# A change to a kernel

A Trainium2 kernel in raw Bass. Each change is traced through the code before it is run; then its result is given, and at the end why.

## The inputs

From the reference program:

~~~python
kernel_name = 'mk_adaln_ffn_d2_seqx_r4_e2e80c'
~~~

The reference program's inputs, by name, type and shape:

~~~text
x: float32 [32, 64, 1024]
cond_512: float32 [32, 128]
L0_cond_weights: float32 [4, 64, 64, 3]
L0_cond_biases: float32 [4, 64]
L0_cond_mod_w: float32 [4, 64, 128]
L0_cond_mod_b: float32 [4, 64]
L0_ffn_A: float32 [64, 16, 1024]
L0_ffn_B: float32 [64, 1024, 16]
L0_ffn_Wr: float32 [64, 1024]
L1_cond_weights: float32 [4, 64, 64, 3]
L1_cond_biases: float32 [4, 64]
L1_cond_mod_w: float32 [4, 64, 128]
L1_cond_mod_b: float32 [4, 64]
L1_ffn_qweight: int32 [128, 1024]
L1_ffn_scales: float32 [1024, 1]
L1_ffn_zeros: float32 [1024, 1]
L1_ffn_bias: float32 [1024]
~~~

## The kernel

This version passes the check below. Parts that the changes do not touch are left out, as marked.

~~~python
from contextlib import ExitStack
import numpy as np
import concourse.bass as bass
import concourse.mybir as mybir
F32 = mybir.dt.float32
F32R = mybir.dt.float32r
I32 = mybir.dt.int32
ALU = mybir.AluOpType
ACT = mybir.ActivationFunctionType
AX = mybir.AxisListType
class Buffers:
    pass
B, C, D = 32, 64, 1024
STYLE = 128
P = 128
NPAIR = B // 2
H = D // 2
DOWN_PAIRS, R_PAIRS, E_PAIRS = 3, 4, 4
NE, RANK = 64, 16
KR = NE * RANK
GROUPS = ((0, 384), (384, 768), (768, NE + KR))
ONES, QCOLS = 2, 342
KT = D // P
TAPS = 3
LAYERS = 4
SCALE = 1.0 / float(np.sqrt(C * TAPS ** 2))
# ... lines 27 to 32 left out
def program(nc, t):
    with ExitStack() as outer:
        def sem(name):
            return outer.enter_context(nc.semaphore(name))
        def tensor(stack, name, shape, dt):
            return stack.enter_context(nc.sbuf_tensor(name, shape, dt))
        conv_ps = [outer.enter_context(nc.psum_tensor(f"conv_ps{i}", [P, 512], F32)) for i in range(2)]
        fold_ps = [outer.enter_context(nc.psum_tensor(f"fold_ps{i}", [P, 512], F32)) for i in range(2)]
        prod_ps = [outer.enter_context(nc.psum_tensor(f"prod_ps{i}", [P, 512], F32)) for i in range(2)]
# ... lines 42 to 44 left out
        w1_hi, w1_lo = tensor(outer, "w1_hi", [P, 2, P], F32R), tensor(outer, "w1_lo", [P, 2, P], F32R)
        fold3_hi, fold3_lo = tensor(outer, "fold3_hi", [P, 2, P], F32R), tensor(outer, "fold3_lo", [P, 2, P], F32R)
        fold2_hi, fold2_lo = tensor(outer, "fold2_hi", [P, 6 * C], F32R), tensor(outer, "fold2_lo", [P, 6 * C], F32R)
        down_T = tensor(outer, "down_T", [P, DOWN_PAIRS, C], F32)
        style_tab = tensor(outer, "style_tab", [P, LAYERS, B], F32)
        demod_tab = tensor(outer, "demod_tab", [P, LAYERS, B], F32)
        scale1, bias1, scale2, scale3, bias4 = [tensor(outer, n, [P, B], F32) for n in ("scale1", "bias1", "scale2", "scale3", "bias4")]
        cond_edge = tensor(outer, "cond_edge", [P, 2, B], F32)
        x_in = [tensor(outer, f"x_in{a}", [P, H + 1], F32) for a in range(2)]
        x_scratch = nc.dram_tensor("x_after_first", [NPAIR, P, D], F32, kind="Internal").ap()
        S = Buffers()
        S.link = sem("link")
        S.edges_clear = sem("edges_clear")
        S.edges_loaded = sem("edges_loaded")
        S.edges_copied = sem("edges_copied")
        S.ident_ready = sem("ident_ready")
        S.eps_ready = sem("eps_ready")
        S.pool_link = sem("pool_link")
        S.style_loaded, S.taps_loaded, S.cols_loaded = sem("style_loaded"), sem("taps_loaded"), sem("cols_loaded")
        S.w1_loaded, S.f3_loaded, S.w2_loaded = sem("w1_loaded"), sem("f3_loaded"), sem("w2_loaded")
        S.down_loaded, S.up_loaded, S.turn_loaded = sem("down_loaded"), sem("up_loaded"), sem("turn_loaded")
        S.down_blurred, S.up_blurred, S.turn_blurred = sem("down_blurred"), sem("up_blurred"), sem("turn_blurred")
        S.hi = {g: sem(f"hi_{g}") for g in ("w1", "f3", "f2", "turn", "w2", "down")}
        S.lo = {g: sem(f"lo_{g}") for g in ("w1", "f3", "f2", "turn", "w2", "down")}
        S.down_ready = sem("down_ready")
        S.scale3_ready = sem("scale3_ready")
        S.a_hi_ready, S.a_lo_ready = sem("a_hi_ready"), sem("a_lo_ready")
        S.style_done = sem("style_done")
        S.style_sq_ready = sem("style_sq_ready")
# ... lines 74 to 79 stand in the diff
        S.tables_ready = sem("tables_ready")
        S.inner_done = sem("inner_done")
        S.inner_ready = sem("inner_ready")
        S.root_ready = sem("root_ready")
        S.bias4_ready = sem("bias4_ready")
        S.edge_ready = sem("edge_ready")
        S.edge_done = sem("edge_done")
        S.edges_done = sem("edges_done")
        S.fold3_done = sem("fold3_done")
        S.fold_in_hi = sem("fold_in_hi")
        S.fold_in_ready = sem("fold_in_ready")
        S.fold3_ready = sem("fold3_ready")
        S.fold2_done = sem("fold2_done")
        S.fold3_hi = sem("fold3_hi")
        S.fold2_ready = sem("fold2_ready")
        S.fold2_lo = sem("fold2_lo")
        S.cond_done = sem("cond_done")
        S.cond_out = sem("cond_out")
        S.fold2_hi = sem("fold2_hi")
        S.xin_loaded0 = sem("xin_loaded0")
        S.xin_loaded1 = sem("xin_loaded1")
        S.layer1_done = sem("layer1_done")
        S.xin_hi = sem("xin_hi")
        S.xin_split = sem("xin_split")
        S.cond_ready = sem("cond_ready")
        S.layer1_scaled = sem("layer1_scaled")
        S.layer1_hi = sem("layer1_hi")
        S.layer1_ready = sem("layer1_ready")
        S.turned = sem("turned")
        S.xt_hi = sem("xt_hi")
        S.xt_ready = sem("xt_ready")
        S.x1_ready = sem("x1_ready")
        S.hidden_done = sem("hidden_done")
        S.gated = sem("gated")
        S.gated_turned = sem("gated_turned")
        S.hgt_ready = sem("hgt_ready")
        S.out_done = sem("out_done")
        S.top_max = sem("top_max")
        S.exp_ready = sem("exp_ready")
        S.hgt_hi = sem("hgt_hi")
        S.tail = sem("tail")
        S.res_loaded = sem("res_loaded")
        S.slot_loaded = [sem(f"slot_loaded{k}") for k in range(SLOTS)]
        S.rowsum_read = sem("rowsum_read")
        S.zeros_added = sem("zeros_added")
        S.biased = sem("biased")
        S.y_ready = sem("y_ready")
        S.x1_stored = sem("x1_stored")
        S.quant_loaded = sem("quant_loaded")
        S.consts_loaded = sem("consts_loaded")
        S.ident_clear = sem("ident_clear")
        S.ones_ready = sem("ones_ready")
        S.y_stored = sem("y_stored")
        S.last_stored = sem("last_stored")
        S.quant_ready = sem("quant_ready")
        S.nibble_ready = sem("nibble_ready")
        S.b_hi_ready = sem("b_hi_ready")
        S.b_lo_ready = sem("b_lo_ready")
        S.a_loaded = [sem(f"a_loaded{k}") for k in range(KT)]
        S.b_loaded = [sem(f"b_loaded{k}") for k in range(KT)]
        x_pairs, out_pairs = t["x"], t["out"]
        def low(out, whole, hi):
            return nc.vector.tensor_tensor(out, whole, hi.bitcast(F32), ALU.subtract)
        link_count = [0]
        def link(v, ins):
            link_count[0] += 1
            ins.then_inc(S.link, 1)
            v.wait_ge(S.link, link_count[0])
# ... lines 148 to 158 left out
        def setup_inputs(stack, L, s):
            T = lambda n, s: tensor(stack, f"L{L}_{n}", s, F32)
# ... lines 161 to 166 left out
        def setup_kept(stack, L, s):
            T = lambda n, s: tensor(stack, f"L{L}_{n}", s, F32)
# ... lines 169 to 172 left out
        def setup_down(stack, L, s):
            T = lambda n, s: tensor(stack, f"L{L}_{n}", s, F32)
            s.down_three = T("down_three", [P, 4, C])
            s.down_raw, s.down_sum = T("down_raw", [P, 4, C]), T("down_sum", [P, 2, C])
        def setup_up(stack, L, s):
            T = lambda n, s: tensor(stack, f"L{L}_{n}", s, F32)
            s.up_sum, s.up = T("up_sum", [P, 2, C]), T("up", [P, 6, C])
            s.style_sq = T("style_sq", [P, LAYERS, B])
            s.var, s.root, s.newton = T("var", [P, LAYERS * B]), T("root", [P, LAYERS * B]), T("newton", [P, LAYERS * B])
        def setup_turn(stack, L, s):
            T = lambda n, s: tensor(stack, f"L{L}_{n}", s, F32)
            if not L:
                s.three = T("three", [P, P])
            s.turn_raw, s.turn_out, s.turn_in = T("turn_raw", [P, 11, C]), T("turn_out", [P, 8, C]), T("turn_in", [P, 8, C])
# ... lines 187 to 196 stand in the diff
                s.edge[i], s.edge_hi[i], s.edge_lo[i] = T(f"side{i}", [P, 2, n, B]), T(f"side_hi{i}", [P, 2, n, B], F32R), T(f"side_lo{i}", [P, 2, n, B], F32R)
                s.edge[i + 2], s.edge_hi[i + 2], s.edge_lo[i + 2] = s.edge[i], s.edge_hi[i], s.edge_lo[i]
            s.scaled = T("side_scaled", [P, 2, 3, B])
        mod_b = lambda s, l: s.cols[:, l:l + 1]
        bias_of = lambda s, l: s.cols[:, LAYERS + l:LAYERS + l + 1]
        def first_loads(sp, L, s):
            sp.dma_start(s.head[:, :], t[f"L{L}_head"]).then_inc(S.style_loaded, 16)
            sp.dma_start(s.taps[:, :, :, :], t[f"L{L}_taps"]).then_inc(S.taps_loaded, 16)
            sp.dma_start(s.w1_raw[:, :], t[f"L{L}_w1"]).then_inc(S.w1_loaded, 16)
        def edge_weight_loads(sp, L, s):
            sp.dma_start(s.turn_raw[:, 3:8, :], t[f"L{L}_turn"]).then_inc(S.turn_loaded, 16)
            sp.dma_start(s.w2_raw[:, :], t[f"L{L}_w2"]).then_inc(S.w2_loaded, 16)
        def edge_loads(sp, s, samples):
            src = x_scratch.rearrange("p (two c) (f j) -> c (p two) f j", two=2, f=2)[:, samples, :, :]
# ... lines 211 to 216 left out
        def edge_copies(v, s, bufs):
            v.wait_ge(S.x1_ready, 2 * NPAIR + 1)
            v.wait_ge(S.edges_clear, 1)
            for two in range(2):
                n = B - 2 + two
                rows = bufs.res[two * C:(two + 1) * C, :].rearrange("c (f j) -> c f j", f=2)
# ... lines 223 to 229 left out
        def style_tensor(pe, L, s):
            pe.wait_ge(S.style_loaded, 16 * (L + 1))
# ... lines 232 to 234 left out
        def squares_tensor(pe, L, s):
            pe.wait_ge(S.style_sq_ready, L + 1)
# ... lines 237 to 239 left out
            last.then_inc(S.squares_done, 1)
        def inner_tensor(pe, L, s, step):
# ... lines 242 to 267 stand in the diff
            nc.scalar.activation(down_T[:, :, :], s.down[:, 1:4, :], ACT.Identity).then_inc(S.down_ready, 1)
        def act_root(act, L, s):
            act.wait_ge(S.squares_done, L + 1)
            if L == 0:
# ... lines 272 to 278 stand in the diff
                pe.wait_ge(S.ident_ready, 1)
                pe.wait_ge(S.three_ready, 1)
                steps = [(s.three, s.down_raw[:, 0:2, :], 0), (s.three, s.down_raw[:, 2:4, :], 1), (ident, s.down_raw[:, 1:2, :], 0),
# ... lines 282 to 291 stand in the diff
                n = blocks.shape[1]
# ... lines 293 to 311 stand in the diff
            for n, two in enumerate((slice(0, 4, 3), slice(2, 0, -1))):
# ... lines 313 to 327 stand in the diff
        pool_links = [0]
        def pool_link(pool, ins):
# ... lines 330 to 368 left out
        def sums_vector(v, L, s):
# ... lines 370 to 375 left out
            end = LAYERS + 2 if L else LAYERS
# ... lines 377 to 416 left out
        def inner_vector(v, L, s, step):
            V = nc.vector
            v.wait_ge(S.inner_done, 2 * L + step + 1)
            if step == 0:
                link(v, V.tensor_tensor(s.inner[:, :], inner_ps[L][:, 0:B], scale3[:, :], ALU.mult))
                V.scalar_tensor_tensor(out=s.inner[:, :], in0=s.inner[:, :], scalar=SCALE, in1=s.bias3[:, :], op0=ALU.mult, op1=ALU.add).then_inc(S.inner_ready, 1)
            else:
                link(v, V.scalar_tensor_tensor(out=bias4[:, :], in0=inner_ps[L][:, B:2 * B], scalar=SCALE, in1=demod_tab[:, 3, :], op0=ALU.mult, op1=ALU.mult))
                V.tensor_scalar(bias4[:, :], bias4[:, :], bias_of(s, 3), None, ALU.add).then_inc(S.bias4_ready, 1)
        def edge_tensor(pe, L, s, layer):
            flat = lambda ap: ap.rearrange("p s j b -> p s (j b)")
# ... lines 428 to 434 stand in the diff
                for m in range(2):
                    last = products(sides(prod_ps[m], 2), (2 * m, 2 * m + 1), tiles(s.turn_hi), tiles(s.turn_lo), part(s.edge_hi, 1, 2), part(s.edge_lo, 1, 2))
            elif layer == 2:
                last = products(sides(prod_ps[0], 3), (0, 1), tiles(s.w2_hi), tiles(s.w2_lo), part(s.edge_hi, 2, 3), part(s.edge_lo, 2, 3))
            else:
                for side in range(2):
                    one = lambda w: (lambda i: w[3][:, side, i, :])
                    last = products(prod_ps[1][:, side * B:(side + 1) * B], (2 + side, 1 + side, side), windows(s.down_hi), windows(s.down_lo), one(s.edge_hi), one(s.edge_lo))
            last.then_inc(S.edge_done, 1)
        def edge_vector(v, L, s, step):
            V = nc.vector
            lo_half, hi_half = slice(0, C), slice(C, P)
            def wide(tab, like, rows=slice(0, P)):
                return tab[rows, :].unsqueeze(1).broadcast_to([rows.stop - rows.start, like, B])
# ... lines 449 to 519 left out
        def act_fold_start(act, c, bufs, first=False):
            if first:
                act.wait_ge(S.scale3_ready, bufs.first_sample // B + 1)
                act.wait_ge(S.down_ready, bufs.first_sample // B + 1)
            if not first or bufs.first_sample:
                act.wait_ge(S.fold3_done, c)
                act.nop(nofuse=True)
            for a in range(2):
                nc.scalar.activation(bufs.v_hi[:, :, a, :], down_T[:, :, :], ACT.Identity, scale=at(scale3, c, a, bufs)).then_inc(S.fold_in_hi, 1)
# ... lines 529 to 533 left out
        def pe_fold3(pe, c, bufs, first=False):
# ... lines 535 to 548 left out
        def act_fold3(act, c, bufs, first=False):
# ... lines 550 to 563 left out
        def pe_fold2(pe, c, bufs, first=False):
            pe.wait_ge(S.fold3_ready, 2 * c + 2)
            if first:
                pe.wait_ge(S.lo["f2"], bufs.first_sample // B + 1)
            if not first or bufs.first_sample:
                pe.wait_ge(S.fold2_hi, 2 * c)
                pe.wait_ge(S.fold2_ready, c)
            for n, (tile, m, block) in enumerate(FOLD2):
                out = fold_ps[1][:, block * P:(block + 2) * P]
                for i, (w, r) in enumerate(((fold2_hi, bufs.r_hi), (fold2_hi, bufs.r_lo), (fold2_lo, bufs.r_hi))):
                    last = nc.tensor.matmul(out, windows(w)(tile), r[:, m:R_PAIRS:2, :, :], start=(n == 0 and i == 0),
                                            stop=(n == len(FOLD2) - 1 and i == 2), skip_group_check=True)
            last.then_inc(S.fold2_done, 1)
        def act_fold2(act, c, bufs, first=False):
# ... lines 578 to 596 left out
        def act_split(act, c, a, bufs, first=False):
# ... lines 598 to 604 left out
        def dve_split(v, c, a, bufs, first=False):
# ... lines 606 to 613 left out
        def pe_layer1(pe, c, a, bufs, first=False):
# ... lines 615 to 621 left out
        def act_layer1(act, c, a, bufs):
            act.wait_ge(S.layer1_done, 2 * c + a + 1)
            act.nop(nofuse=True)
            ps, hi = conv_ps[a], bufs.h_hi[a]
            nc.scalar.activation(ps[:, :], ps[:, :], ACT.Identity, bias=at(bias1, c, a, bufs), scale=at(scale1, c, a, bufs)).then_inc(S.layer1_scaled, 1)
            act.wait_ge(S.layer1_scaled, 2 * c + a + 1)
            nc.scalar.activation(hi[0:C, 1:H + 1], ps[0:C, :], ACT.Identity)
            nc.scalar.activation(hi[C:P, 2:H + 2], ps[C:P, :], ACT.Identity).then_inc(S.layer1_hi, 1)
# ... lines 630 to 640 left out
        def act_cond(act, c, a, bufs):
            act.wait_ge(S.cond_done, 2 * c + a + 1)
            act.nop(nofuse=True)
            nc.scalar.activation(bufs.cond[:, a, 1:H - 1], conv_ps[a][:, 1:H - 1], ACT.Identity, bias=at(bias4, c, a, bufs),
                                 scale=at(demod_tab[:, LAYERS - 1, :], c, a, bufs)).then_inc(S.cond_out, 1)
# ... lines 646 to 658 left out
        def pe_turn(pe, f, bufs, packed):
            for a in range(2):
                pe.wait_ge(S.cond_ready, 2 * f + a + 1)
                for j in range(4):
                    cols = slice(j, H, 4) if packed else slice(j * P, (j + 1) * P)
                    last = nc.tensor.transpose(turn_ps[a][:, j * P:(j + 1) * P], bufs.cond[:, a, cols], ident[:, :])
                last.then_inc(S.turned, 1)
        def act_turn(act, f, bufs):
            for a in range(2):
                act.wait_ge(S.turned, 2 * f + a + 1)
                nc.scalar.activation(bufs.xt_hi[:, :, a * C:(a + 1) * C], turn_ps[a][:, :].rearrange("p (k o) -> p k o", k=KT),
                                     ACT.Identity).then_inc(S.xt_hi, 1)
        def dve_turn(v, f, bufs):
            for a in range(2):
                v.wait_ge(S.xt_hi, 2 * f + a + 1)
# ... lines 674 to 690 stand in the diff
            for k in range(KT):
                if n == 0:
                    pe.wait_ge(S.a_lo_ready, k + 1)
                last = nc.tensor.matmul(out, bufs.xt_hi[:, k, :], bufs.a_lo[:, k, cols], start=False, stop=(k == KT - 1))
            last.then_inc(S.hidden_done, 1)
        def pe_hidden(pe, f, n, bufs):
# ... lines 697 to 699 left out
            cols = slice(*GROUPS[n])
# ... lines 701 to 712 left out
        def pe_adapter_out_hi(pe, f, bufs, n):
            pe.wait_ge(S.hgt_ready, 2 * f + 2)
            cols = slice(n * 512, (n + 1) * 512)
# ... lines 716 to 720 left out
        def pe_adapter_out_lo(pe, f, bufs, n):
            cols = slice(n * 512, (n + 1) * 512)
# ... lines 723 to 727 left out
        def pe_adapter_out(pe, f, bufs, n):
            pe.wait_ge(S.hgt_ready, 2 * f + 2)
            cols = slice(n * 512, (n + 1) * 512)
# ... lines 731 to 786 left out
        def pe_quant(pe, f, n, bufs, apart=False):
# ... lines 788 to 797 left out
        def dve_second_residual(v, f, bufs, apart=False, last=False):
# ... lines 799 to 821 left out
        set0, set1 = Buffers(), Buffers()
        conv = Buffers()
        conv_buffers(conv)
        level0 = ExitStack()
        buf0 = level_buffers(conv, 0)
        T0 = lambda n, s, d=F32: tensor(level0, n, s, d)
        buf0.a_hi = T0("a_hi", [P, KT, NE + KR], F32R)
        with ExitStack() as stage:
            a_raw = tensor(stage, "a_raw", [P, KT, NE + KR], F32)
        buf0.a_lo = T0("a_lo", [P, KT, NE + KR], F32R)
        buf0.scores, buf0.rest, buf0.rest2 = T0("scores", [P, NE]), T0("rest", [P, NE]), T0("rest2", [P, NE])
        buf0.chosen = buf0.rest
        buf0.gate_exp, buf0.gate, buf0.top = T0("gate_exp", [P, NE]), T0("gate", [P, NE]), T0("top", [P, 2 * 8])
        buf0.neg_max, buf0.norm = T0("neg_max", [P, 1]), T0("norm", [P, 3])
        buf0.cond = T0("cond0", [P, 2, H])
# ... lines 837 to 840 left out
        buf0.b_hi = T0("b_hi", [P, KT, D], F32R)
# ... lines 842 to 848 left out
        buf0.b_lo = T0("b_lo", [P, KT, D], F32R)
        buf0.xt, buf0.res = T0("xt0", [P, KT, 2, P], F32R), T0("res0", [P, D])
        buf0.xt_hi, buf0.xt_lo = buf0.xt[:, :, 0, :], buf0.xt[:, :, 1, :]
        setup_inputs(level0, 1, set1)
        setup_kept(level0, 1, set1)
        buf0.gated = buf0.cond[:, :, :].rearrange("p a h -> p (a h)")
# ... lines 855 to 879 left out
        def act_a(act, first, end):
            act_chunks(act, first, end, S.a_loaded, a_raw, buf0.a_hi, S.a_hi_ready)
        def act_b(act, first, end):
            act_chunks(act, first, end, S.b_loaded, b_raw, buf0.b_hi, S.b_hi_ready)
        def dve_a(v, first, end):
            for k in range(first, end):
                v.wait_ge(S.a_hi_ready, k + 1)
                low(buf0.a_lo[:, k, :], a_raw[:, k, :], buf0.a_hi[:, k, :]).then_inc(S.a_lo_ready, 1)
        def dve_b(v, first, end):
            for k in range(first, end):
                v.wait_ge(S.b_hi_ready, k + 1)
                low(buf0.b_lo[:, k, :], b_raw[:, k, :], buf0.b_hi[:, k, :]).then_inc(S.b_lo_ready, 1)
        def dve_nibbles(v, first, end):
            for k in range(first, end):
                if k >= 2:
                    v.wait_ge(S.quant_ready, k - 1)
                nc.vector.tensor_scalar(nibble[k % 2][:, :], packed[:, :], 4 * k, 15, ALU.logical_shift_right, ALU.bitwise_and).then_inc(S.nibble_ready, 1)
        def act_nibbles(act, first, end):
# ... lines 898 to 930 stand in the diff
            first_loads(sp, 1, set1)
            sp.dma_start(set1.f3_raw[:, :], t["L1_f3"]).then_inc(S.f3_loaded, 16)
            sp.dma_start(set1.cols[:, :], t["L1_cols"]).then_inc(S.cols_loaded, 16)
            with sp.Fori(1, NPAIR - 1) as i:
                sp.wait_ge(S.xin_split, 2 * i + 2)
                sp_load(sp, i + 1, True)
            sp.wait_ge(S.xin_split, 2 * NPAIR)
# ... lines 938 to 940 left out
            sp.dma_start(set1.down_raw[:, :, :], t["L1_down"]).then_inc(S.down_loaded, 16)
            sp.dma_start(set1.up[:, 1:5, :], t["L1_up"]).then_inc(S.up_loaded, 16)
# ... lines 943 to 960 left out
            for n in range(3):
                cols = slice(max(n * QCOLS, ONES) - ONES, (n + 1) * QCOLS - ONES)
                sp.wait_ge(S.y_ready, NPAIR + n)
                sp.dma_start(out_pairs[NPAIR - 1][:, cols], buf1[(END - 1) % SLOTS].res[:, cols]).then_inc(S.last_stored, 16)
            sp.wait_ge(S.last_stored, 48)
        @block.gpsimd
        def _(pool):
# ... lines 968 to 970 left out
            nc.gpsimd.affine_select(out=ident[:, :], in_=ident[:, :], compare_op=ALU.not_equal, fill=1.0, base=0,
                                    pattern=[[-1, P]], channel_multiplier=1).then_inc(S.ident_ready, 1)
# ... lines 973 to 982 stand in the diff
                pool.dma_start(x_scratch[i], buf0.res[:, :]).then_inc(S.x1_stored, 16)
                pool.wait_ge(S.x1_stored, 16 * i + 16)
                pool.dma_start(buf0.res[:, :], x_pairs[i + 1]).then_inc(S.res_loaded, 16)
# ... lines 986 to 1031 left out
            pool.wait_ge(S.y_stored, 16 * (NPAIR - 1))
        @block.tensor
        def _(pe):
# ... lines 1035 to 1067 stand in the diff
                    pe_turn(pe, i, buf0, False)
                    pe_layer1(pe, c, 1, conv)
                    pe_fold3(pe, c, conv, second)
                    pe_hidden(pe, i, 0, buf0)
                    pe_fold2(pe, c, conv, second)
# ... lines 1073 to 1181 left out
        def _(act):
            def edge_tiles(L, s):
                act.wait_ge(S.turn_blurred, L + 1)
                tile_hi(L, s, "turn")
                act.wait_ge(S.w2_loaded, 16 * (L + 1))
                tile_hi(L, s, "w2")
                tile_hi(L, s, "down")
            def ready(L):
                act.wait_ge(S.bias4_ready, L + 1)
                act.wait_ge(S.edges_done, L + 1)
            def split(c, bufs, first=False):
                for a in range(2):
                    act_split(act, c, a, bufs, first)
# ... lines 1195 to 1239 stand in the diff
                    act_fold2(act, c, conv)
                    act_exp(act, i, buf0)
                    act_b(act, 4, KT)
                else:
                    act_turn(act, i, buf0)
                    act_layer1(act, c, 0, conv)
# ... lines 1246 to 1266 left out
            tile_hi(1, set1, "w1")
            act.wait_ge(S.f3_loaded, 32)
            tile_hi(1, set1, "f3")
# ... lines 1270 to 1277 left out
            tile_hi(1, set1, "f2")
# ... lines 1279 to 1354 left out
        def _(v):
            v.sem_inc(S.x1_ready, 1)
            v.sem_inc(S.rowsum_read, 1)
            for a in range(2):
                nc.vector.memset(x_in[a][0:C, H:H + 1], 0.0)
                pads = nc.vector.memset(x_in[a][C:P, 0:1], 0.0)
            pads.then_inc(S.pads_ready, 1)
            def split(c, bufs, first=False):
# ... lines 1363 to 1405 stand in the diff
                    dve_layer1(v, c, 0, conv)
                    dve_fold3(v, c, conv)
# ... lines 1408 to 1533 left out
    head = np.concatenate([cond.T] + [twice(mod_w[l].T) for l in range(LAYERS)], axis=1)
    cols = np.concatenate([twice(mod_b).T, twice(biases).T], axis=1)
# ... lines 1536 to 1552 left out
    sides = lambda first, last: np.stack([np.concatenate(first, axis=2), np.concatenate(last, axis=2)], axis=1).transpose(2, 1, 0, 3)
    out["x_edge"] = np.concatenate([sides([even[:, :, 0:4]], [even[:, :, H - 3:H], pad]),
                                    sides([pad, odd[:, :, 0:3]], [odd[:, :, H - 4:H]])], axis=0)
    for L in range(2):
        g = [a[f"L{L}_cond_{n}"] for n in ("weights", "biases", "mod_w", "mod_b")]
        out.update({f"L{L}_{n}": v for n, v in level_arrays(a["cond_512"], *g).items()})
    rows = lambda m: m.reshape(m.shape[0], KT // 2, P, 2).transpose(2, 1, 3, 0).reshape(P, KT, m.shape[0])
# ... lines 1560 to 1580 left out
~~~

## The check

Each version is built for the chip and then run in the instruction-level simulator with its race detector on. The run must end, and the outputs must be finite and agree with the reference within bounds. A version can fail by a data race, a semaphore race, a deadlock, NaN or inf, wrong values, a read of memory that it has not written, or a refusal by the build. The simulator fills memory that was never written with NaN and refuses most reads of bytes that still belong to an earlier tile.

## Change 1, to the kernel above

~~~diff
--- before.py
+++ after.py
@@ -74,6 +74,8 @@
         S.style_tab_ready = sem("style_tab_ready")
         S.pads_ready = sem("pads_ready")
         S.tiles_cleared = sem("tiles_cleared")
+        S.sides_cleared = sem("sides_cleared")
+        S.down_wide = sem("down_wide")
         S.three_ready = sem("three_ready")
         S.head_blurred = {g: sem(f"head_blurred_{g}") for g in ("down", "f2", "turn")}
         S.squares_done = sem("squares_done")
@@ -187,10 +189,14 @@
         def setup_edges(stack, L, s):
             T = lambda n, s, d=F32: tensor(stack, f"L{L}_{n}", s, d)
             s.w2_raw, s.turn = T("w2_raw", [P, 2 * P]), T("turn", [P, 8, C])
+            s.x_edge = T("x_edge", [P, 2, B, 4])
+            if not L:
+                s.edge = [T("side0", [P, 2, 4, B]), T("side1", [P, 2, 3, B]), T("side2", [P, 2, 4, B])]
+                s.scaled, s.turned = T("side_scaled", [P, 2, 3, B]), T("side_turned", [P, 2, 2, 2, B])
+                return
             s.w2_hi, s.w2_lo = T("w2_hi", [P, 2, P], F32R), T("w2_lo", [P, 2, P], F32R)
             s.turn_hi, s.turn_lo = T("turn_hi", [P, 4, P], F32R), T("turn_lo", [P, 4, P], F32R)
             s.down_hi, s.down_lo = T("down_hi", [P, 5 * C], F32R), T("down_lo", [P, 5 * C], F32R)
-            s.x_edge = T("x_edge", [P, 2, B, 4])
             s.edge, s.edge_hi, s.edge_lo = [None] * 4, [None] * 4, [None] * 4
             for i in range(2):
                 n = 4 - i
@@ -242,26 +248,32 @@
             pe.wait_ge(S.inner_ready, 2 * L + step + 1)
             nc.tensor.matmul(inner_ps[L][:, step * B:(step + 1) * B], s.wsum_T[:, LAYERS + step].rearrange("i two o -> i (two o)"),
                              (s.bias2, s.inner)[step][0:C, :], start=True, stop=True).then_inc(S.inner_done, 1)
+        FOLD_GROUPS = ("w1", "f3", "f2")
         TURN_TILES = ((4, 7), (0, 3), (6, 5), (2, 1))
         flat2 = lambda w: w[:, :, :].rearrange("p q m -> p (q m)")
         def tile_group(s, group):
-            return {"w1": (flat2(w1_hi), flat2(w1_lo), s.w1_raw[:, :]),
-                    "f3": (flat2(fold3_hi), flat2(fold3_lo), s.f3_raw[:, :]),
-                    "w2": (flat2(s.w2_hi), flat2(s.w2_lo), s.w2_raw[:, :]),
-                    "f2": (fold2_hi[:, :], fold2_lo[:, :], flat2(s.up)),
-                    "turn": (flat2(s.turn_hi), flat2(s.turn_lo), flat2(s.turn)),
-                    "down": (s.down_hi[:, :], s.down_lo[:, :], flat2(s.down))}[group]
+            if group == "w1":
+                return flat2(w1_hi), flat2(w1_lo), s.w1_raw[:, :]
+            if group == "f3":
+                return flat2(fold3_hi), flat2(fold3_lo), s.f3_raw[:, :]
+            if group == "f2":
+                return fold2_hi[:, :], fold2_lo[:, :], flat2(s.up)
+            if group == "w2":
+                return flat2(s.w2_hi), flat2(s.w2_lo), s.w2_raw[:, :]
+            if group == "turn":
+                return flat2(s.turn_hi), flat2(s.turn_lo), flat2(s.turn)
+            return s.down_hi[:, :], s.down_lo[:, :], flat2(s.down)
         def tile_hi(L, s, group):
             hi, _, raw = tile_group(s, group)
             scale = SCALE if group in ("w1", "f3", "w2") else 1.0
             nc.scalar.activation(hi, raw, ACT.Identity, scale=scale).then_inc(S.hi[group], 1)
         def raw_lo(v, L, s, group):
             hi, lo, raw = tile_group(s, group)
-            v.wait_ge(S.hi[group], L + 1)
+            v.wait_ge(S.hi[group], L + 1 if group in FOLD_GROUPS else L)
             nc.vector.scalar_tensor_tensor(out=lo, in0=raw, scalar=SCALE, in1=hi.bitcast(F32), op0=ALU.mult, op1=ALU.subtract).then_inc(S.lo[group], 1)
         def blurred_lo(pool, L, s, group):
             hi, lo, blurred = tile_group(s, group)
-            pool.wait_ge(S.hi[group], L + 1)
+            pool.wait_ge(S.hi[group], L + 1 if group in FOLD_GROUPS else L)
             nc.gpsimd.tensor_tensor(lo, blurred, hi.bitcast(F32), ALU.subtract).then_inc(S.lo[group], 1)
         def act_down(act, L, s):
             act.wait_ge(S.down_blurred, L)
@@ -272,7 +284,7 @@
                 act.wait_ge(S.eps_ready, 1)
             nc.scalar.activation(s.root[:, :], tables_ps[L][:, 256:256 + LAYERS * B], ACT.Sqrt, bias=eps_col[:, 0:1],
                                  scale=SCALE * SCALE).then_inc(S.root_ready, 1)
-        head_ps = {"down": fold_ps[1], "f2": prod_ps[1], "turn": prod_ps[1]}
+        head_ps = {"down": fold_ps[1][:, 0:3 * C], "f2": fold_ps[1][:, 3 * C:7 * C], "turn": prod_ps[1]}
         def head_blur(pe, s, group):
             if group == "down":
                 pe.wait_ge(S.down_loaded, 16)
@@ -282,10 +294,10 @@
                          (ident, s.down_raw[:, 0:1, :], 1), (ident, s.down_raw[:, 3:4, :], 1), (ident, s.down_raw[:, 2:3, :], 2)]
             elif group == "f2":
                 pe.wait_ge(S.up_loaded, 16)
+                pe.wait_ge(S.down_ready, 1)
                 steps = [(ident, s.up[:, 1:5, :], 0), (s.three, s.up[:, 1:3, :], 1), (s.three, s.up[:, 3:5, :], 1)]
             else:
                 pe.wait_ge(S.turn_loaded, 16)
-                pe.wait_ge(S.lo["f2"], 1)
                 raw = s.turn_raw[:, 3:8, :]
                 steps = [(ident, raw, 0), (s.three, raw, 1), (s.three, raw, 2), (ident, raw, 3)]
             for i, (w, blocks, first) in enumerate(steps):
@@ -293,19 +305,9 @@
                 last = nc.tensor.matmul(head_ps[group][:, first * C:(first + n) * C], w[:, :], blocks.rearrange("p q c -> p (q c)"),
                                         start=(i == 0), stop=(i == len(steps) - 1), skip_group_check=True)
             last.then_inc(S.head_blurred[group], 1)
-        def head_tile(s, group):
-            return {"f2": (fold2_hi[:, C:5 * C], fold2_lo[:, C:5 * C], head_ps["f2"][:, 0:4 * C], SCALE / 4),
-                    "turn": (flat2(s.turn_hi), flat2(s.turn_lo), flat2(s.turn), 1.0),
-                    "down": (s.down_hi[:, C:4 * C], s.down_lo[:, C:4 * C], flat2(down_T), 1.0)}[group]
-        def head_hi(act, s, group):
-            hi, _, whole, scale = head_tile(s, group)
-            if group == "down":
-                act.wait_ge(S.down_ready, 1)
-            elif group == "turn":
-                act.wait_ge(S.turn_blurred, 1)
-            else:
-                act.wait_ge(S.head_blurred[group], 1)
-            nc.scalar.activation(hi, whole, ACT.Identity, scale=scale).then_inc(S.hi[group], 1)
+        def head_hi(act, s):
+            act.wait_ge(S.head_blurred["f2"], 1)
+            nc.scalar.activation(fold2_hi[:, C:5 * C], head_ps["f2"][:, 0:4 * C], ACT.Identity, scale=SCALE / 4).then_inc(S.hi["f2"], 1)
         def head_turn(act, s):
             act.wait_ge(S.head_blurred["turn"], 1)
             blocks = head_ps["turn"][:, :].rearrange("p (h j c) -> p h j c", h=2, j=4)
@@ -313,15 +315,81 @@
                 last = nc.scalar.activation(s.turn[:, 4 * n:4 * n + 4, :].rearrange("p (h j) c -> p h j c", h=2), blocks[:, ::-1, two, :],
                                             ACT.Identity, scale=SCALE / 4)
             last.then_inc(S.turn_blurred, 1)
-        def head_lo(v, s, group):
-            v.wait_ge(S.hi[group], 1)
+        def head_wide(act, s):
+            act.wait_ge(S.down_ready, 1)
+            nc.scalar.activation(s.down[:, 1:4, :], down_T[:, :, :], ACT.Identity).then_inc(S.down_wide, 1)
+        def head_lo(v, s):
+            v.wait_ge(S.hi["f2"], 1)
             v.wait_ge(S.tiles_cleared, 1)
-            hi, lo, whole, scale = head_tile(s, group)
-            if scale == 1.0:
-                last = low(lo, whole, hi)
+            nc.vector.scalar_tensor_tensor(out=fold2_lo[:, C:5 * C], in0=head_ps["f2"][:, 0:4 * C], scalar=SCALE / 4, in1=fold2_hi[:, C:5 * C].bitcast(F32),
+                                           op0=ALU.mult, op1=ALU.subtract).then_inc(S.lo["f2"], 1)
+        def head_edge_tensor(pe, s, layer):
+            sides = lambda ps, j: ps[:, 0:2 * j * B].rearrange("p (s j) -> p s j", s=2)
+            part = lambda k, i, j: s.edge[k][:, :, i:i + j, :].rearrange("p s j b -> p s (j b)")
+            def sums(out, stationary, moving):
+                n = len(stationary)
+                for i in range(n):
+                    last = nc.tensor.matmul(out, stationary[i], moving[i], start=(i == 0), stop=(i == n - 1))
+                return last
+            pe.wait_ge(S.edge_ready, layer + 1)
+            if layer in (0, 2):
+                if layer:
+                    pe.wait_ge(S.w2_loaded, 16)
+                raw = s.w2_raw if layer else s.w1_raw
+                last = sums(sides(prod_ps[0], 3), [raw[:, i * P:(i + 1) * P] for i in range(2)], [part(layer, i, 3) for i in range(2)])
+            elif layer == 1:
+                pe.wait_ge(S.turn_blurred, 1)
+                w = s.turn[:, :, :].rearrange("p q c -> p (q c)")
+                for m in range(2):
+                    last = sums(sides(prod_ps[m], 2), [w[:, (2 * m + i) * P:(2 * m + i + 1) * P] for i in range(2)], [part(1, i, 2) for i in range(2)])
             else:
-                last = nc.vector.scalar_tensor_tensor(out=lo, in0=whole, scalar=scale, in1=hi.bitcast(F32), op0=ALU.mult, op1=ALU.subtract)
-            last.then_inc(S.lo[group], 1)
+                pe.wait_ge(S.down_wide, 1)
+                w = s.down[:, :, :].rearrange("p q c -> p (q c)")
+                for side in range(2):
+                    last = sums(prod_ps[1][:, side * B:(side + 1) * B], [w[:, q * C:q * C + P] for q in (2 + side, 1 + side, side)],
+                                [s.edge[1][:, side, i, :] for i in range(3)])
+            last.then_inc(S.edge_done, 1)
+        def head_edge_vector(v, s, step):
+            V = nc.vector
+            lo_half, hi_half = slice(0, C), slice(C, P)
+            def wide(tab, like, rows=slice(0, P)):
+                return tab[rows, :].unsqueeze(1).broadcast_to([rows.stop - rows.start, like, B])
+            six = lambda ap: ap[:, :, :, :].rearrange("p s j b -> p (s j) b")
+            blocks = lambda ps, n: ps[:, 0:n * B].rearrange("p (j b) -> p j b", b=B)
+            if step == 0:
+                v.wait_ge(S.edges_loaded, 16)
+                for side in range(2):
+                    last = V.tensor_tensor(s.edge[0][:, side, :, :], s.x_edge[:, side, :, :].rearrange("p b j -> p j b"),
+                                           wide(style_tab[:, 0, :], 4), ALU.mult)
+                last.then_inc(S.edge_ready, 1)
+            if step == 1:
+                v.wait_ge(S.edge_done, 1)
+                v.wait_ge(S.sides_cleared, 1)
+                link(v, V.scalar_tensor_tensor(out=six(s.scaled), in0=blocks(prod_ps[0], 6), scalar=SCALE, in1=wide(scale1, 6), op0=ALU.mult, op1=ALU.mult))
+                for side, rows, src, dst in ((0, lo_half, slice(0, 3), slice(0, 3)), (0, hi_half, slice(0, 2), slice(1, 3)),
+                                             (1, lo_half, slice(1, 3), slice(0, 2)), (1, hi_half, slice(0, 3), slice(0, 3))):
+                    last = V.tensor_tensor(s.edge[1][rows, side, dst, :], s.scaled[rows, side, src, :], wide(bias1, src.stop - src.start, rows), ALU.add)
+                last.then_inc(S.edge_ready, 1)
+            if step == 2:
+                v.wait_ge(S.edge_done, 2)
+                for m in range(2):
+                    last = V.tensor_tensor(s.turned[:, m, :, :, :].rearrange("p s j b -> p (s j) b"), blocks(prod_ps[m], 4), wide(scale2, 4), ALU.mult)
+                link(v, last)
+                for m, side, rows, src, dst in ((0, 0, lo_half, slice(0, 2), slice(0, 3, 2)), (0, 0, hi_half, slice(0, 1), slice(2, 3)),
+                                                (0, 1, lo_half, slice(1, 2), slice(1, 2)), (0, 1, hi_half, slice(0, 2), slice(1, 4, 2)),
+                                                (1, 0, slice(0, P), slice(0, 2), slice(1, 4, 2)), (1, 1, slice(0, P), slice(0, 2), slice(0, 3, 2))):
+                    last = V.tensor_tensor(s.edge[2][rows, side, dst, :], s.turned[rows, m, side, src, :], wide(s.bias2, len(range(4)[src]), rows), ALU.add)
+                link(v, last)
+                V.tensor_tensor(s.edge[2][lo_half, 0, 0, :], s.edge[2][lo_half, 0, 0, :], s.edge2[lo_half, :], ALU.add)
+                V.tensor_tensor(s.edge[2][hi_half, 1, 3, :], s.edge[2][hi_half, 1, 3, :], s.edge2[hi_half, :], ALU.add).then_inc(S.edge_ready, 1)
+            if step == 3:
+                v.wait_ge(S.edge_done, 3)
+                link(v, V.scalar_tensor_tensor(out=six(s.scaled), in0=blocks(prod_ps[0], 6), scalar=SCALE, in1=wide(scale3, 6), op0=ALU.mult, op1=ALU.mult))
+                V.tensor_tensor(six(s.edge[1]), six(s.scaled), wide(s.bias3, 6), ALU.add).then_inc(S.edge_ready, 1)
+            if step == 4:
+                v.wait_ge(S.edge_done, 4)
+                link(v, V.tensor_tensor(cond_edge[:, :, :], blocks(prod_ps[1], 2), wide(demod_tab[:, 3, :], 2), ALU.mult))
+                V.tensor_scalar(cond_edge[:, :, :], cond_edge[:, :, :], bias_of(s, 3), None, ALU.add).then_inc(S.edges_done, 1)
         def head_down(act, s):
             act.wait_ge(S.head_blurred["down"], 1)
             nc.scalar.activation(flat2(down_T), head_ps["down"][:, 0:DOWN_PAIRS * C], ACT.Identity, scale=SCALE / 8).then_inc(S.down_ready, 1)
@@ -428,7 +496,7 @@
             part = lambda w, k, j: (lambda i: flat(w[k][:, :, i:i + j, :]))
             sides = lambda ps, j: ps[:, 0:2 * j * B].rearrange("p (s j) -> p s j", s=2)
             pe.wait_ge(S.edge_ready, 4 * L + layer + 1)
-            pe.wait_ge(S.lo[("w1", "turn", "w2", "down")[layer]], L + 1)
+            pe.wait_ge(S.lo[("w1", "turn", "w2", "down")[layer]], L + 1 if layer == 0 else L)
             if layer == 0:
                 last = products(sides(prod_ps[0], 3), (0, 1), tiles(w1_hi), tiles(w1_lo), part(s.edge_hi, 0, 3), part(s.edge_lo, 0, 3))
             elif layer == 1:
@@ -674,17 +742,17 @@
                 low(bufs.xt_lo[:, :, a * C:(a + 1) * C], turn_ps[a][:, :].rearrange("p (k o) -> p k o", k=KT),
                     bufs.xt_hi[:, :, a * C:(a + 1) * C]).then_inc(S.xt_ready, 1)
         hidden_ps = (prod_ps[0], prod_ps[1], turn_ps[1])
-        def pe_hidden_hi(pe, f, n, bufs):
-            if n == 0:
+        def pe_hidden_hi(pe, f, chunk, end, bufs):
+            if chunk == 0:
                 pe.wait_ge(S.xt_ready, 2 * f + 2)
                 pe.wait_ge(S.x1_ready, 2 * f + 1)
-            cols = slice(*GROUPS[n])
-            out = hidden_ps[n][:, 0:cols.stop - cols.start]
-            for k in range(KT):
-                if n == 0:
-                    pe.wait_ge(S.a_hi_ready, k + 1)
-                for w in (bufs.xt_hi, bufs.xt_lo):
-                    nc.tensor.matmul(out, w[:, k, :], bufs.a_hi[:, k, cols], start=(k == 0 and w is bufs.xt_hi), stop=False)
+            for k in range(chunk, end):
+                pe.wait_ge(S.a_hi_ready, k + 1)
+                for n in range(3):
+                    cols = slice(*GROUPS[n])
+                    for w in (bufs.xt_hi, bufs.xt_lo):
+                        nc.tensor.matmul(hidden_ps[n][:, 0:cols.stop - cols.start], w[:, k, :], bufs.a_hi[:, k, cols],
+                                         start=(k == 0 and w is bufs.xt_hi), stop=False)
         def pe_hidden_lo(pe, f, n, bufs):
             cols = slice(*GROUPS[n])
             out = hidden_ps[n][:, 0:cols.stop - cols.start]
@@ -898,33 +966,37 @@
             for k in range(first, end):
                 act.wait_ge(S.nibble_ready, k + 1)
                 nc.scalar.activation(quant[:, k, ONES:], nibble[k % 2][:, :], ACT.Identity).then_inc(S.quant_ready, 1)
+        def sp_sample(sp, pair, a):
+            rows = pair[a * C:(a + 1) * C, :]
+            done = (S.xin_loaded0, S.xin_loaded1)[a]
+            sp.dma_start(x_in[a][0:C, 0:H], rows[:, 0:H]).then_inc(done, 16)
+            sp.dma_start(x_in[a][C:P, 1:H + 1], rows[:, H:D]).then_inc(done, 16)
         def sp_load(sp, c, first):
-            src = x_pairs if first else x_scratch
             for a in range(2):
-                rows = src[c if first else c - NPAIR, a * C:(a + 1) * C, :]
-                done = (S.xin_loaded0, S.xin_loaded1)[a]
-                sp.dma_start(x_in[a][0:C, 0:H], rows[:, 0:H]).then_inc(done, 16)
-                sp.dma_start(x_in[a][C:P, 1:H + 1], rows[:, H:D]).then_inc(done, 16)
+                sp_sample(sp, x_pairs[c] if first else x_scratch[c - NPAIR], a)
         block = outer.enter_context(nc.Block())
         @block.sync
         def _(sp):
-            first_loads(sp, 0, set0)
+            sp.dma_start(set0.head[:, :], t["L0_head"]).then_inc(S.style_loaded, 16)
+            sp.dma_start(set0.taps[:, :, :, :], t["L0_taps"]).then_inc(S.taps_loaded, 16)
             sp.dma_start(set0.cols[:, :], t["L0_cols"]).then_inc(S.cols_loaded, 16)
+            sp.dma_start(set0.down_raw[:, :, :], t["L0_down"]).then_inc(S.down_loaded, 16)
+            sp.dma_start(set0.x_edge[:, :, :, :], t["x_edge"]).then_inc(S.edges_loaded, 16)
+            sp.dma_start(set0.w1_raw[:, :], t["L0_w1"]).then_inc(S.w1_loaded, 16)
+            sp_sample(sp, x_pairs[0], 0)
             sp.dma_start(set0.f3_raw[:, :], t["L0_f3"]).then_inc(S.f3_loaded, 16)
-            sp.dma_start(set0.down_raw[:, :, :], t["L0_down"]).then_inc(S.down_loaded, 16)
-            sp_load(sp, 0, True)
             sp.dma_start(set0.up[:, 1:5, :], t["L0_up"]).then_inc(S.up_loaded, 16)
-            sp.dma_start(set0.x_edge[:, :, :, :], t["x_edge"]).then_inc(S.edges_loaded, 16)
+            sp_sample(sp, x_pairs[0], 1)
             edge_weight_loads(sp, 0, set0)
             for k in range(KT):
-                if k == KT // 2:
-                    sp.wait_ge(S.xin_split, 2)
-                    sp_load(sp, 1, True)
                 sp.dma_start(a_raw[:, k, :], t["adapter_in"][:, k, :]).then_inc(S.a_loaded[k], 16)
+            sp.wait_ge(S.xin_split, 2)
+            sp_load(sp, 1, True)
             sp.wait_ge(S.style_done, 1)
-            sp.wait_ge(S.style_sq_ready, 1)
-            sp.wait_ge(S.down_ready, 1)
-            for group in ("w1", "f3", "f2", "turn", "w2", "down"):
+            sp.wait_ge(S.tables_ready, 1)
+            sp.wait_ge(S.turn_blurred, 1)
+            sp.wait_ge(S.edge_done, 1)
+            for group in FOLD_GROUPS:
                 sp.wait_ge(S.lo[group], 1)
             for k in range(KT):
                 sp.dma_start(b_raw[:, k, :], t["adapter_out"][:, k, :]).then_inc(S.b_loaded[k], 16)
@@ -973,10 +1045,9 @@
             pool.wait_ge(S.ident_ready, 1)
             nc.gpsimd.tensor_scalar(set0.three[:, :], ident[:, :], 3.0, None, ALU.mult).then_inc(S.three_ready, 1)
             for w in (fold2_hi, fold2_lo):
-                nc.gpsimd.memset(w[:, :].rearrange("p (q c) -> p q c", c=C)[:, 0:6:5, :].bitcast(F32), 0.0)
-            for w in (set0.down_hi, set0.down_lo):
-                clear = nc.gpsimd.memset(w[:, :].rearrange("p (q c) -> p q c", c=C)[:, 0:5:4, :].bitcast(F32), 0.0)
+                clear = nc.gpsimd.memset(w[:, :].rearrange("p (q c) -> p q c", c=C)[:, 0:6:5, :].bitcast(F32), 0.0)
             clear.then_inc(S.tiles_cleared, 1)
+            pool.wait_ge(S.cond_done, 1)
             pool.dma_start(buf0.res[:, :], x_pairs[0]).then_inc(S.res_loaded, 16)
             def next_residual(i):
                 pool.wait_ge(S.x1_ready, 2 * i + 3)
@@ -1035,33 +1106,32 @@
             style_tensor(pe, 0, set0)
             head_blur(pe, set0, "down")
             squares_tensor(pe, 0, set0)
+            head_blur(pe, set0, "f2")
+            head_blur(pe, set0, "turn")
+            head_edge_tensor(pe, set0, 0)
             pe_layer1(pe, 0, 0, buf0, True)
-            head_blur(pe, set0, "f2")
             pe_fold3(pe, 0, buf0, True)
             pe_layer1(pe, 0, 1, buf0, True)
+            head_edge_tensor(pe, set0, 1)
             pe_fold2(pe, 0, buf0, True)
-            edge_tensor(pe, 0, set0, 0)
             inner_tensor(pe, 0, set0, 0)
-            head_blur(pe, set0, "turn")
             pe_cond(pe, 0, 0, buf0)
             inner_tensor(pe, 0, set0, 1)
-            edge_tensor(pe, 0, set0, 1)
+            head_edge_tensor(pe, set0, 2)
             pe_cond(pe, 0, 1, buf0)
-            edge_tensor(pe, 0, set0, 2)
+            head_edge_tensor(pe, set0, 3)
             pe.wait_ge(S.ident_ready, 1)
             def first_step(i, first, conv=buf0):
                 c = i + 1
                 second = conv is not buf0
                 pe_layer1(pe, c, 0, conv, second)
                 if first:
-                    edge_tensor(pe, 0, set0, 3)
+                    pe_turn(pe, i, buf0, False)
                     pe_layer1(pe, c, 1, conv)
-                    pe_turn(pe, i, buf0, False)
                     pe_fold3(pe, c, conv)
-                    for n in range(3):
-                        pe_hidden_hi(pe, i, n, buf0)
-                        if n == 1:
-                            pe_fold2(pe, c, conv)
+                    pe_hidden_hi(pe, i, 0, 6, buf0)
+                    pe_fold2(pe, c, conv)
+                    pe_hidden_hi(pe, i, 6, KT, buf0)
                     for n in range(3):
                         pe_hidden_lo(pe, i, n, buf0)
                 else:
@@ -1195,45 +1265,44 @@
             nc.scalar.preload_act_table(ACT.Sqrt)
             act.wait_ge(S.w1_loaded, 16)
             tile_hi(0, set0, "w1")
-            act.wait_ge(S.f3_loaded, 16)
-            tile_hi(0, set0, "f3")
             head_down(act, set0)
             act.wait_ge(S.pads_ready, 1)
             act_split(act, 0, 0, buf0, True)
+            act.wait_ge(S.f3_loaded, 16)
+            tile_hi(0, set0, "f3")
             act_root(act, 0, set0)
+            head_hi(act, set0)
             act_split(act, 0, 1, buf0, True)
+            head_turn(act, set0)
+            nc.scalar.preload_act_table(ACT.Exp)
             act_fold_start(act, 0, buf0, True)
-            head_hi(act, set0, "f2")
             act.wait_ge(S.tables_ready, 1)
+            act_layer1(act, 0, 0, buf0)
             act_fold3(act, 0, buf0, True)
-            act_layer1(act, 0, 0, buf0)
+            act.wait_ge(S.sides_cleared, 1)
+            head_wide(act, set0)
+            act_layer1(act, 0, 1, buf0)
+            act_a(act, 0, 1)
             act_fold2(act, 0, buf0, True)
-            head_turn(act, set0)
-            head_hi(act, set0, "turn")
-            act_layer1(act, 0, 1, buf0)
-            act.wait_ge(S.w2_loaded, 16)
-            tile_hi(0, set0, "w2")
-            head_hi(act, set0, "down")
+            act_a(act, 1, 3)
             split(1, buf0)
             act.wait_ge(S.bias4_ready, 1)
             act_cond(act, 0, 0, buf0)
-            act_a(act, 0, 2)
+            act_a(act, 3, 4)
+            act_fold_start(act, 1, buf0)
             act_cond(act, 0, 1, buf0)
-            act_fold_start(act, 1, buf0)
-            nc.scalar.preload_act_table(ACT.Exp)
-            act_a(act, 2, 3)
+            act_a(act, 4, 5)
             def first_step(i, first, conv=buf0):
                 c = i + 1
                 second = conv is not buf0
                 if first:
-                    act_layer1(act, c, 0, conv)
-                    act_a(act, 3, 4)
                     act.wait_ge(S.edges_done, 1)
                     for a in range(2):
                         act_ends(act, 0, a, buf0)
-                    act_a(act, 4, 5)
+                    act_a(act, 5, 6)
                     act_turn(act, i, buf0)
-                    act_a(act, 5, KT)
+                    act_layer1(act, c, 0, conv)
+                    act_a(act, 6, KT)
                     act_fold3(act, c, conv)
                     act_layer1(act, c, 1, conv)
                     act_b(act, 0, 4)
@@ -1363,43 +1432,43 @@
                 for a in range(2):
                     dve_split(v, c, a, bufs, first)
             dve_pads(v, conv)
+            nc.vector.memset(set0.edge[1][C:P, 0, 0, :], 0.0)
+            nc.vector.memset(set0.edge[1][0:C, 1, 2, :], 0.0)
+            nc.vector.memset(set0.edge[2][:, :, :, :], 0.0)
+            nc.vector.memset(set0.down[:, 0:5:4, :], 0.0).then_inc(S.sides_cleared, 1)
             sums_vector(v, 0, set0)
             style_vector(v, 0, set0)
+            head_edge_vector(v, set0, 0)
             raw_lo(v, 0, set0, "w1")
-            raw_lo(v, 0, set0, "f3")
             tap_sums_vector(v, set0)
             dve_split(v, 0, 0, buf0, True)
+            raw_lo(v, 0, set0, "f3")
             tables_vector(v, 0, set0)
             dve_fold_start(v, 0, buf0)
             dve_split(v, 0, 1, buf0, True)
-            head_lo(v, set0, "f2")
-            edge_vector(v, 0, set0, 0)
+            head_lo(v, set0)
+            head_edge_vector(v, set0, 1)
             dve_fold3(v, 0, buf0)
             bias_vector(v, 0, set0)
             dve_layer1(v, 0, 0, buf0)
+            inner_vector(v, 0, set0, 0)
             dve_fold2(v, 0, buf0)
-            edge_vector(v, 0, set0, 1)
-            inner_vector(v, 0, set0, 0)
-            head_lo(v, set0, "turn")
+            head_edge_vector(v, set0, 2)
             dve_layer1(v, 0, 1, buf0)
             inner_vector(v, 0, set0, 1)
-            raw_lo(v, 0, set0, "w2")
-            edge_vector(v, 0, set0, 2)
+            head_edge_vector(v, set0, 3)
             split(1, buf0)
-            head_lo(v, set0, "down")
-            edge_vector(v, 0, set0, 3)
+            head_edge_vector(v, set0, 4)
             dve_fold_start(v, 1, buf0)
             dve_a(v, 0, 1)
-            edge_vector(v, 0, set0, 4)
             def first_step(i, first=False, conv=buf0):
                 c = i + 1
                 if first:
+                    dve_turn(v, i, buf0)
                     dve_layer1(v, c, 0, conv)
-                    dve_a(v, 1, 2)
-                    dve_turn(v, i, buf0)
-                    dve_a(v, 2, 5)
+                    dve_a(v, 1, 4)
                     dve_fold3(v, c, conv)
-                    dve_a(v, 5, KT)
+                    dve_a(v, 4, KT)
                     dve_layer1(v, c, 1, conv)
                 else:
                     dve_turn(v, i, buf0)
~~~

### Trace

1. Hunks in order.
 - Semaphores `sides_cleared` and `down_wide` are added.
 - `setup_edges` gives level 0 only fp32 `edge[0..2]`, `scaled`, `turned`, `x_edge`, `w2_raw`, `turn`.
 - `tile_group` becomes lazy. Waits on `hi`/`lo` of turn, w2, down drop from `L + 1` to `L`.
 - `head_ps` moves "f2" to `fold_ps[1]` columns 192..447. "down" keeps 0..191, and "turn" keeps `prod_ps[1]`.
 - `head_hi`/`head_lo` shrink to f2. `head_wide`, `head_edge_tensor`, `head_edge_vector` are new.
 - `pe_hidden_hi` runs k outermost over three banks.
 - The SP load order and its waits before `b_raw` change. Pool waits `cond_done`.
 - The PE, ACT and DVE prologues and the first step are reordered, with four new DVE memsets.

2. Are names missing for level 0? `tile_group(set0, ...)` is now called only for w1 and f3, and returns before touching `w2_hi` or `down_hi`. The old eager dict evaluated `flat2(s.down)` for set0, so `set0.down` exists. Its allocation is left out. The removed tensors (w2, turn, down hi/lo, split sides) are larger than the 4.5 KiB of level 0 sides, so space does not grow.

3. Semaphore totals. Level 0 no longer increments `hi`/`lo` for turn, w2, down. At level 1 the first increment gives 1, and the waits ask `L` = 1. `turn_blurred` is still 1 after `head_turn`, so the level 1 wait for 2 holds. `edge_ready` gets increments in steps 0, 1, 2, 3, total 4, and level 1 asks 4 + layer + 1. `edge_done` totals 4. These agree with `edge_tensor`.

4. PSUM bank `fold_ps[1]`. `head_blur` "f2" waits `down_ready` 1, which is the completion of the ACT read in `head_down`. Its start clears the bank's written bits, but the down data is already consumed and f2's first matmul covers all four blocks. ACT reads after `head_blurred["f2"]`, and DVE reads after `hi["f2"]`. `pe_fold2` with first=True and first_sample 0 would skip the count waits, yet its printed text has `pe.wait_ge(S.lo["f2"], ...)` with value 1, and that closes the bank.

5. Banks `prod_ps`. "turn" goes to `prod_ps[1]`, ACT reads it, and layer 1 writes there only after `turn_blurred` 1. Layer 0 writes `prod_ps[0]`. Layer 1 rewrites it after `edge_ready` 2, which follows DVE's linked read. Layer 2 waits `edge_ready` 3, after both banks were read. Layer 3 writes `prod_ps[1]` after `edge_ready` 4. The hidden matmuls wait `xt_ready` 2, which DVE issues after step 4. Aliases of `tables_ps` and `inner_ps` are left out, so whether early layer 0 meets them cannot be read.

6. Does PE read `w1_raw` before it lands? `head_edge_tensor` layer 0 waits only `edge_ready` 1, and `x_edge` is queued before w1. That order proves nothing about w1. But PE passed `pe.wait_ge(S.down_ready, 1)` in `head_blur` f2, and ACT issues `head_down` after `act.wait_ge(S.w1_loaded, 16)`. The chain holds. Layer 2 waits `w2_loaded` itself.

7. Scales. Raw w1 and w2 lack SCALE, and steps 1 and 3 apply `scalar=SCALE`. `turn` carries SCALE / 4 from `head_turn`, `down` carries SCALE / 8 from `head_down`, and steps 2 and 4 apply none. Both matmul operands are F32. Windows `q * C : q * C + P` with q at most 3 end at 5C = 320, inside `down`.

8. Unwritten bytes. `edge[1]`: step 1 writes side 0 low 0..2, side 0 high 1..2, side 1 low 0..1, side 1 high 0..2. The two memsets write the remaining blocks. `edge[2]` is cleared whole. Step 2's destinations in side 0 low are 0, 2 and 1, 3, and in side 0 high 2 and 1, 3, leaving 0 zero. Side 1 mirrors this. `down` blocks 0 and 4 come from the memset, 1..3 from `head_wide`, which ACT issues after `sides_cleared`, and PE waits `down_wide`. All written.

9. DVE after DVE. The Trainium skill's VectorE page says program order does not make a same-engine read-after-write safe. Step 0 reads `style_tab` just after `style_vector`. That body is left out, though it also derives `style_sq` from the table and so needs a wait inside. Step 1 reads `scale1` as `in1`. Formerly it ran after `dve_fold3`, whose `fold3_hi` came from ACT after `tables_ready`. Now the DVE waits before it include `fold_in_hi`, `xin_hi`, `hi["f2"]`, `edge_done` 1, `sides_cleared`, and none visibly implies `tables_ready`. ACT's fold start does follow `scale3_ready`, so a `scale1` written before scale3, or linked inside `tables_vector`, is covered. Those lines are left out, and this stays open.

10. Is `bias1` computed before step 1, given `bias_vector` follows? `act_layer1` reads it with only `tables_ready` before it. `tables_ready` cannot sit in `bias_vector`, since the old `dve_fold3` ahead of it needed ACT past that wait. So it belongs to the tables. Bias2 for step 2 comes after `inner_vector` 0, which waits `inner_done` 1, itself after `inner_ready`. The scaled and turned tensors are linked before reading.

11. Deadlock walk.
 - PE style, down, squares, f2, turn, edge 0 need only loads, `down_ready` and DVE step 0.
 - ACT `head_turn` needs the turn load, issued with no SP wait ahead.
 - DVE `dve_fold_start` 0 needs ACT past `head_turn`. ACT then needs `tables_ready`, already issued by DVE.
 - PE edge 1 needs DVE step 1, then fold2 needs `dve_fold3`, and inner 0 needs `bias_vector`. DVE reaches all without fold2. `inner_vector` 0 now precedes `dve_fold2`, and PE issues inner 0 right after fold2's matmuls.
 - SP `sp_load(sp, 1)` waits `xin_split` 2, then ACT split(1) proceeds.
 - Pool's `cond_done` 1 comes from `pe_cond` 0, which needs no residual.

12. First step. Hidden k = 0..5 needs `a_hi_ready` 6. ACT does chunks 0, 1..2, 3, 4, then 5 before `act_turn`, so all six precede `xt_ready`. Fold2(1) needs `dve_fold3` 1, which follows `dve_a` 1..3 and ACT's fold3, after chunks 6, 7. k = 6, 7 then pass. The three groups open together are in three banks (`prod_ps[0]`, `prod_ps[1]`, `turn_ps[1]`), so no start clears another's bits.

13. SP before `b_raw`: `edge_done` 1 covers the new PE read of `w1_raw`, and `turn_blurred` covers the turn load. `w2_raw` and `s.turn` are read later. They share `setup_edges` with `x_edge` and the sides, which the old waits did not guard to their end either. The overlay lines are left out.

14. Weighing: counts, banks, scales and the walk close. The riskiest new access is PE's `w1_raw`, closed by `pe.wait_ge(S.down_ready, 1)` behind ACT's `w1_loaded`. The open place is `scale1` in step 1, where an unseen order in `tables_vector` decides. If it fails, a data race there would be met first. The forecast is a pass, with that reserve.

Verdict before the run: it passes the check (chance of passing: 64 in 100).

### Result

The version failed with a data race.

~~~text
RaceCondition: Single-core race (core 0)
READ(scale1) without proper synchronization with prior op WRITE(scale1) which is DVE instruction #49, but this READ is only synchronized with DVE instructions through #48.
Prior Instruction I-4008 : DVE TensorTensor out=[dt.float32@scale1_set:[[32, 128], [1, 32]]] in=[dt.float32@demod_tab_set:[[128, 128], [1, 32]], dt.float32@demod_tab_set+32:[[128, 128], [1, 32]]] op=AluOpType.mult 
Current Instruction I-4023 : DVE TensorScalarPtr wait:S[sides_cleared]>=1 out=[dt.float32@L0_side_scaled_set:[[192, 128], [1, 192]]] in=[dt.float32@prod_ps0_set:[[512, 128], [1, 192]], 0.041666666666666664, dt.float32@scale1_set:[[32, 128], [0, 6], [1, 32]]] op0=AluOpType.mult reverse0=False op1=AluOpType.mult reverse1=False apply_transpose=False is_tensor_scalar_addr=False is_scalar_tensor_tensor=True is_tensor_tensor_scan=False negate_second_output=False  update:S[link]++1
~~~

## Trying a fix

Step 9 found it: I-4008 writes `scale1` as DVE #49, and I-4023, step 1's `link`ed operation, is ordered only through #48; its printed wait is `sides_cleared`. The repair must supply completion of the tables: `tables_ready`, which already guards ACT's read of `scale1`.

~~~diff
--- before.py
+++ after.py
@@ -366,4 +366,5 @@
                 v.wait_ge(S.edge_done, 1)
                 v.wait_ge(S.sides_cleared, 1)
+                v.wait_ge(S.tables_ready, 1)
                 link(v, V.scalar_tensor_tensor(out=six(s.scaled), in0=blocks(prod_ps[0], 6), scalar=SCALE, in1=wide(scale1, 6), op0=ALU.mult, op1=ALU.mult))
                 for side, rows, src, dst in ((0, lo_half, slice(0, 3), slice(0, 3)), (0, hi_half, slice(0, 2), slice(1, 3)),
~~~

`act_layer1` reads `scale1` behind `tables_ready` 1, so that count likely covers DVE #49. `tables_vector` stands earlier in the DVE stream, so the wait adds no cycle, count or byte. The `link` calls in steps 1 and 2 order the later reads of `bias1`, `s.bias2` and `s.edge2`. What remains is a second fault hidden so far, chiefly in the overlay that `b_raw` loads touch, whose lines are left out. Chance of passing: 75 in 100.

The patched version passed the check.

The run confirms that waiting for `tables_ready` 1 orders the read; the patched version was not run on a chip. The patch cures the fault and keeps the reordering. Step 1 can no longer start before the tables are signalled, which may include table writes that it does not read. The forecast guessed at the left-out body of `tables_vector`, as it says. The printed lines show no other place to mend.

## Why change 1 failed

The checker's rule decides: an earlier DVE write is ordered before a DVE read only by a wait that covers it or an explicit drain. Before the change, step 1 ran after `dve_fold3`, `dve_layer1` and `dve_fold2`, so DVE likely inherited that order through ACT's `act.wait_ge(S.tables_ready, 1)`.

The Trainium skill's VectorE page measures that one intervening DVE op removes the staleness. `head_lo` issues one in between, so a chip would likely read the right values.

The trace in hindsight. Step 9 reached the place and wrote that "none visibly implies `tables_ready`", then left it open on the guess that "a `scale1` written before scale3, or linked inside `tables_vector`, is covered". Step 14 turned this into a pass. The message refutes the guess.

Printed lines leaned against it. ACT runs `act_fold_start`, which waits `scale3_ready`, and only then `act.wait_ge(S.tables_ready, 1)` before `act_layer1` reads `scale1`. A second wait placed there suggests that `scale3_ready` does not cover `scale1`.

The list of waits in step 9 omits `tiles_cleared`, which `head_lo` waits for; Pool raises it, and its printed lines do not wait for the tables, so it would not have covered the write. Step 11 says that PE's early work needs "only loads, `down_ready` and DVE step 0", but printed lines there also wait for `ident_ready`, `three_ready` and `style_sq_ready`. The omission did not cause this failure.

Step 13 says the old waits did not guard `x_edge` to its end. They included `lo["turn"]` and `lo["down"]`, which DVE raised after `edge_vector` step 0, the likely reader of `x_edge`, and `lo["w2"]`, which followed the reads of `w2_raw`. Neither run reports a fault there. These counts, recounted, hold: 4.5 KiB of level 0 sides, windows ending at 320, `edge_ready` and `edge_done` totalling 4.

To carry over. When a DVE consumer is moved ahead of work that waited on another engine, check whether that work had carried the order from an earlier DVE write, here `scale1`. If no remaining wait visibly covers the write, rank the race above a pass.
